# A change to a kernel

A Trainium2 kernel in raw Bass. Each change is traced through the code before it is run; then its result is given, and at the end why.

## The inputs

The reference program's inputs, by name, type and shape:

~~~text
x: float32 [4, 128, 128, 128]
L0_conv_ln0_g: float32 [128]
L0_conv_ln0_b: float32 [128]
L0_conv_ln1_g: float32 [128]
L0_conv_ln1_b: float32 [128]
L0_conv_ln2_g: float32 [128]
L0_conv_ln2_b: float32 [128]
L0_conv_W_out: float32 [128, 128]
L0_conv_W_whiten: float32 [128, 128]
L0_conv_W_key: float32 [512, 128]
L0_conv_W_recep: float32 [128, 128]
L0_conv_W_value: float32 [128, 512]
L0_ffn_router_w: float32 [128, 8]
L0_ffn_router_b: float32 [8]
L0_ffn_expert_w: float32 [8, 128, 128]
L0_ffn_expert_b: float32 [8, 128]
~~~

## The kernel

This version passes the check below. Parts that the changes do not touch are left out, as marked.

~~~python
from contextlib import ExitStack
import concourse.bass as bass
from concourse import mybir
P = 128
TILES = 4
TOKENS = TILES * P
SLOTS = 2
ACT = mybir.ActivationFunctionType
ALU = mybir.AluOpType
F32 = mybir.dt.float32
F32R = mybir.dt.float32r
U32 = mybir.dt.uint32
EPS_CHANNEL = 1e-6
EPS = 1e-5
DEPTH = 5
FIRST_LOOPED = 6
def metaformer_layer(
    nc: bass.Bass,
    x: bass.AP,
    ln0_g: bass.AP,
    ln0_b: bass.AP,
    ln1_g: bass.AP,
# ... lines 23 to 36 left out
):
    B, C, H, W = x.shape
    HID = w_key_t.shape[1]
    HB = HID // P
    E = router_w.shape[1]
    HALF = E // 2
    PER_IMAGE = H * W // TOKENS
    GROUPS = B * PER_IMAGE
    CHUNKS = 2 * TILES
# ... lines 46 to 49 left out
    with ExitStack() as ctx:
        def sb(name, shape, dt=F32):
            return ctx.enter_context(nc.sbuf_tensor(name, shape, dt))
        def sem(name):
            return ctx.enter_context(nc.semaphore(name))
        bank = [ctx.enter_context(nc.psum_tensor(f"bank{i}", [P, TOKENS], F32)) for i in range(8)]
        turn_a, turn_b, token_sum = bank[0], bank[1], bank[2]
        hidden = [bank[3], bank[4], bank[3], bank[4]]
        expert_ring = [bank[5], bank[6], bank[7], bank[2]]
        def tiled(t):
            return t[:].rearrange("p (t c) -> p t c", t=TILES)
        ident = sb("ident", [P, P])
        over_c = sb("over_c", [P, P])
        less_over_c = sb("less_over_c", [P, P])
        minus_half = sb("minus_half", [P, TILES])
        expert_ids = sb("expert_ids", [P, 2, E])
        g0_row = sb("g0_row", [P, C])
        b0_row = sb("b0_row", [P, C])
        cols = sb("cols", [P, 5])
        g1_col, b1_col, g2_col, b2_col, b2_less_g2 = (cols[:, i:i + 1] for i in range(5))
        wout = sb("wout", [P, C])
# ... lines 71 to 75 left out
        rout_hi = sb("rout_hi", [P, E], F32R)
        rout_lo = sb("rout_lo", [P, E], F32R)
# ... lines 78 to 88 left out
        x_tok = sb("x_tok", [P, SLOTS, TILES, C])
        bn = sb("bn", [P, 4, TILES, 6])
        gap = sb("gap", [P, 4, TILES])
        gap_square = sb("gap_square", [P, 4, TILES])
        both = sb("both", [P, 4, TILES, 2])
        moment = sb("moment", [P, 4, TILES])
        var_eps = sb("var_eps", [P, 4, TILES])
        neg_mean = sb("neg_mean", [P, 4, TILES])
        rstd = sb("rstd", [P, 4, TILES])
        shift = sb("shift", [P, 4, TILES])
        centred = sb("centred", [P, TILES, C])
        t0 = sb("t0", [P, TILES, C])
        z1 = sb("z1", [P, TILES, C])
        silu = sb("silu", [P, TOKENS])
        t1 = sb("t1", [P, TILES, C])
        carried = sb("carried", [P, SLOTS, TILES, C])
        z2 = sb("z2", [P, TILES, C])
# ... lines 106 to 111 left out
        x1 = sb("x1", [P, SLOTS, TILES, C])
        z3 = sb("z3", [P, TILES, C])
        z3_hi = sb("z3_hi", [P, TOKENS], F32R)
        z3_lo = sb("z3_lo", [P, TOKENS], F32R)
# ... lines 116 to 118 left out
        logit_gap = sb("logit_gap", [P, TILES])
        gap_tanh = sb("gap_tanh", [P, TILES])
        top_prob = sb("top_prob", [P, TILES, 2])
        one_hot = sb("one_hot", [P, TILES, 2, E])
        gates = sb("gates", [P, TILES, E])
# ... lines 124 to 127 left out
        weights_loaded, prep_pe, prep_dve, prep_pool = (sem(n) for n in ("weights_loaded", "prep_pe", "prep_dve", "prep_pool"))
        x_loaded = [sem(f"x_loaded{i}") for i in range(SLOTS)]
        y_stored = [sem(f"y_stored{i}") for i in range(SLOTS)]
        x_turned, z1_turned, z2_turned, z3_turned = (sem(n) for n in ("x_turned", "z1_turned", "z2_turned", "z3_turned"))
        att_done, recep_done, value_done, router_done, y_turned = (
            sem(n) for n in ("att_done", "recep_done", "value_done", "router_done", "y_turned"))
        key_done = sem("key_done")
        experts_done = sem("experts_done")
        x_tok_ready, z1_ready, silu_ready, z2_ready, z2_hi_ready = (
            sem(n) for n in ("x_tok_ready", "z1_ready", "silu_ready", "z2_ready", "z2_hi_ready"))
        relu_ready, squared_ready = sem("relu_ready"), sem("squared_ready")
        gate_ready, z3_ready, z3_hi_ready, gap_tanh_ready, y_ready = (
            sem(n) for n in ("gate_ready", "z3_ready", "z3_hi_ready", "gap_tanh_ready", "y_ready"))
        bn_ready, gap_ready, both_ready, gap_square_ready, moment_ready, neg_mean_ready, var_eps_ready = (
            [sem(f"{n}{i}_ready") for i in range(4)] for n in ("bn", "gap", "both", "gap_square", "moment", "neg_mean", "var_eps"))
        centred_ready, t0_ready, t1_ready, carried_ready, z2_lo_ready = (
            sem(n) for n in ("centred_ready", "t0_ready", "t1_ready", "carried_ready", "z2_lo_ready"))
        gated_kv_ready, x1_ready, z3_lo_ready = (sem(n) for n in ("gated_kv_ready", "x1_ready", "z3_lo_ready"))
        top_logit_ready, top_index_ready, logit_gap_ready, top_id_ready, top_prob_ready, one_hot_ready, one_hot_weighted, gates_ready = (
            sem(n) for n in ("top_logit_ready", "top_index_ready", "logit_gap_ready", "top_id_ready", "top_prob_ready",
                             "one_hot_ready", "one_hot_weighted", "gates_ready"))
        weighted_ready = sem("weighted_ready")
        rstd_ready, shift_ready = ([sem(f"{n}{i}_ready") for i in range(4)] for n in ("rstd", "shift"))
        half_sum_ready, quarter_sum_ready = sem("half_sum_ready"), sem("quarter_sum_ready")
        def count(g, per=1, extra=0):
            return (g + 1) * per + extra
        def live(g):
            return 0 <= g < GROUPS if isinstance(g, int) else True
        def wait_for(eng, semaphore, g, per=1, extra=0):
            if live(g):
                eng.wait_ge(semaphore, count(g, per, extra))
        def wait_first(eng, *choices):
            for semaphore, g, per, extra in choices:
                if live(g):
                    eng.wait_ge(semaphore, count(g, per, extra))
                    return
        def run_steps(eng, step):
            for s in range(FIRST_LOOPED):
                step(s, s % 2)
            with eng.Fori(FIRST_LOOPED // 2, last_looped // 2) as pair:
                for k in range(2):
                    step(pair * 2 + k, k)
            for s in range(last_looped, GROUPS + DEPTH):
                step(s, s % 2)
# ... lines 172 to 189 left out
            def step(s, k):
                g = s - 5
                if live(g):
                    wait_for(sp, y_ready, g)
                    sp.dma_start(out_groups[:, g // PER_IMAGE, g % PER_IMAGE, :], y_out[:, 1 - k, :]).then_inc(y_stored[1 - k], 16)
                g = s + 2
                if live(g):
                    wait_for(sp, x_turned, s)
                    sp.dma_start(x_in[:, k, :], x_groups[:, g // PER_IMAGE, g % PER_IMAGE, :]).then_inc(x_loaded[k], 16)
# ... lines 199 to 208 left out
        def _(pe):
            def split_product(dst, lhs_hi, lhs_lo, rhs_hi, rhs_lo):
                pe.matmul(dst, lhs_hi, rhs_hi, start=True, stop=False)
                pe.matmul(dst, lhs_hi, rhs_lo, start=False, stop=False)
                return pe.matmul(dst, lhs_lo, rhs_hi, start=False, stop=True)
# ... lines 214 to 223 left out
                pe.matmul(bank[1 + h][:], over_c[0:1, :], exp_bias[:, part], start=False, stop=True)
            pe.matmul(bank[7][:, 0:E], less_over_c[:], raw_rout[:], start=True, stop=False)
            pe.matmul(bank[7][:, 0:E], over_c[0:1, :], rout_bias[:], start=False, stop=True).then_inc(prep_pe, 1)
            pe.wait_ge(prep_dve, 9)
            def turn(dst, src_tile, done):
                for t in range(TILES):
                    last = pe.transpose(dst[:, t * P:(t + 1) * P], src_tile(t), ident[:])
                last.then_inc(done, 1)
            def step(s, k):
                g = s - 2
                if live(g):
                    wait_for(pe, z2_ready, g)
                    wait_for(pe, z3_lo_ready, s - 4)
                    turn(turn_a, lambda t: z2[:, t, :], z2_turned)
                g = s
                if live(g):
                    pe.wait_ge(x_loaded[k], load_count(g, k))
                    wait_for(pe, silu_ready, s - 1)
                    turn(turn_b, lambda t: x_in[:, k, t * P:(t + 1) * P], x_turned)
                g = s - 1
                if live(g):
                    wait_for(pe, silu_ready, g)
                    wait_for(pe, weighted_ready, s - 5, CHUNKS)
                    for t in range(TILES):
                        last = pe.matmul(token_sum[:, t * C:(t + 1) * C], silu[:, t * P:(t + 1) * P], wout[:], start=True, stop=True)
                    last.then_inc(att_done, 1)
                g = s - 5
                if live(g):
                    wait_for(pe, quarter_sum_ready, g, TILES)
                    wait_first(pe, (z2_lo_ready, s - 2, 1, 0), (z3_lo_ready, s - 4, 1, 0))
                    for t in range(TILES):
                        dst = turn_a[:, t * P:(t + 1) * P]
                        pe.matmul(dst, x1[:, 1 - k, t, :], ident[:], is_transpose=True, start=True, stop=False)
                        pe.matmul(dst, quarter_sum[:, t, 0, :], ident[:], is_transpose=True, start=False, stop=False)
                        last = pe.matmul(dst, quarter_sum[:, t, 1, :], ident[:], is_transpose=True, start=False, stop=True)
                    last.then_inc(y_turned, 1)
                g = s - 4
                if live(g):
                    wait_for(pe, z3_lo_ready, g)
                    wait_first(pe, (x_tok_ready, s, 1, 0), (silu_ready, s - 1, 1, 0))
                    for t in range(TILES):
                        tok = slice(t * P, (t + 1) * P)
                        last = split_product(turn_b[:, t * E:(t + 1) * E], z3_hi[:, tok], z3_lo[:, tok], rout_hi[:], rout_lo[:])
                    last.then_inc(router_done, 1)
                g = s - 3
                if live(g):
                    wait_for(pe, squared_ready, g, HB)
# ... lines 271 to 277 left out
                if live(g):
                    wait_for(pe, z2_lo_ready, g)
                    for j in range(HB):
                        if j < 2:
                            wait_for(pe, relu_ready, g - 1, HB)
                        else:
                            eng_wait = count(g - 1, HB, j - 1)
                            pe.wait_ge(relu_ready, eng_wait)
                        cut = slice(j * P, (j + 1) * P)
                        split_product(hidden[j][:], mix_hi[:, cut], mix_lo[:, cut], z2_hi[:], z2_lo[:]).then_inc(key_done, 1)
                    wait_for(pe, y_ready, s - 5)
                    for t in range(TILES):
                        tok = slice(t * P, (t + 1) * P)
                        last = split_product(turn_a[:, t * C:(t + 1) * C], z2_hi[:, tok], z2_lo[:, tok], mix_hi[:, HID:], mix_lo[:, HID:])
                    last.then_inc(recep_done, 1)
                g = s - 4
                if live(g):
                    for c in range(CHUNKS):
                        t, h = divmod(c, 2)
                        if c == 3:
                            wait_first(pe, (gated_kv_ready, s - 3, 1, 0), (weighted_ready, g - 1, CHUNKS, 0))
# ... lines 299 to 302 left out
                        tok, cut = slice(t * P, (t + 1) * P), slice(h * TOKENS, (h + 1) * TOKENS)
                        split_product(expert_ring[c % 4][:], z3_hi[:, tok], z3_lo[:, tok], exp_hi[:, cut], exp_lo[:, cut]
                                      ).then_inc(experts_done, 1)
                g = s - 3
                if live(g):
                    wait_for(pe, z3_ready, g)
                    wait_first(pe, (gate_ready, s - 2, 1, 0), (y_ready, s - 5, 1, 0))
                    turn(turn_a, lambda t: z3[:, t, :], z3_turned)
                g = s
                if live(g):
                    wait_for(pe, z1_ready, g)
                    wait_for(pe, top_index_ready, s - 4)
                    turn(turn_b, lambda t: z1[:, t, :], z1_turned)
            run_steps(pe, step)
        @block.scalar
        def _(act):
            def normalise(dst, src, ln, g, ready):
                wait_for(act, shift_ready[ln], g)
                for t in range(TILES):
                    last = act.activation(dst[:, t, :], src[:, t, :], ACT.Identity,
                                          bias=shift[:, ln, t:t + 1], scale=rstd[:, ln, t:t + 1])
                last.then_inc(ready, 1)
            act.wait_ge(weights_loaded, 16 * N_LOADS)
            def step(s, k):
                g = s - 2
                if live(g):
                    wait_for(act, z2_turned, g)
                    wait_for(act, recep_done, g - 1)
                    act.activation(z2_hi[:], turn_a[:], ACT.Identity, bias=1.0).then_inc(z2_hi_ready, 1)
                g = s
                if live(g):
                    wait_for(act, x_turned, g)
                    wait_for(act, carried_ready, g - 2)
                    act.activation(x_tok[:, k, :, :], tiled(turn_b), ACT.Copy).then_inc(x_tok_ready, 1)
                g = s - 5
                if live(g):
                    wait_for(act, y_turned, g)
                    if live(g - 2):
                        act.wait_ge(y_stored[1 - k], load_count(g - 2, 1 - k))
                    act.activation(y_out[:, 1 - k, :], turn_a[:], ACT.Copy).then_inc(y_ready, 1)
                g = s - 4
                if live(g):
                    wait_for(act, logit_gap_ready, g)
                    act.activation(gap_tanh[:], logit_gap[:], ACT.Tanh, scale=0.5).then_inc(gap_tanh_ready, 1)
                g = s - 1
                if live(g):
                    wait_for(act, z2_turned, g - 1)
                    normalise(z2, t1, 2, g, z2_ready)
                g = s - 2
                if live(g):
                    for j in range(HB):
                        act.wait_ge(key_done, count(g - 1, HB, j + 1))
                        act.activation(relu[:, j % 2, :], hidden[j][:], ACT.Relu).then_inc(relu_ready, 1)
                        if j == 0:
                            wait_for(act, value_done, g - 1)
                        act.wait_ge(relu_ready, count(g - 1, HB, j + 1))
                        act.activation(squared[:, j, :], relu[:, j % 2, :], ACT.Square).then_inc(squared_ready, 1)
                    wait_for(act, recep_done, g)
                    wait_for(act, gated_kv_ready, g - 1)
                    act.activation(gate_tanh[:], tiled(turn_a), ACT.Tanh, scale=0.5).then_inc(gate_ready, 1)
                g = s
                if live(g):
                    wait_for(act, z1_turned, g - 1)
                    normalise(z1, t0, 1, g, z1_ready)
                g = s - 3
                if live(g):
                    wait_for(act, z3_turned, g - 1)
                    normalise(z3, x1[:, 1 - k], 3, g, z3_ready)
                    wait_for(act, z3_turned, g)
                    wait_for(act, experts_done, g - 1, CHUNKS)
                    act.activation(z3_hi[:], turn_a[:], ACT.Identity, bias=1.0).then_inc(z3_hi_ready, 1)
                g = s
                if live(g):
                    wait_for(act, z1_turned, g)
                    wait_for(act, att_done, g - 1)
                    act.activation(silu[:], turn_b[:], ACT.Silu, bias=b1_col, scale=g1_col).then_inc(silu_ready, 1)
            run_steps(act, step)
        @block.vector
        def _(dve):
# ... lines 382 to 405 left out
            dve.wait_ge(prep_dve, 8)
            dve.tensor_tensor(exp_lo[:], full[:], exp_hi[:].bitcast(F32), ALU.subtract)
            dve.tensor_tensor(rout_lo[:], full_rout[:], rout_hi[:].bitcast(F32), ALU.subtract).then_inc(prep_dve, 1)
            dve.wait_ge(prep_pool, 2)
            def statistics(src, ln, g, factor=1.0, eps=EPS):
                for t in range(TILES):
                    last = dve.bn_stats(bn[:, ln, t, :], src[:, t, :])
                last.then_inc(bn_ready[ln], 1)
                dve.wait_ge(bn_ready[ln], count(g))
                dve.tensor_tensor(gap[:, ln, :], bn[:, ln, :, 1], bn[:, ln, :, 4], ALU.subtract).then_inc(gap_ready[ln], 1)
                dve.tensor_tensor(both[:, ln, :, :], bn[:, ln, :, 1:3], bn[:, ln, :, 4:6], ALU.add).then_inc(both_ready[ln], 1)
                dve.wait_ge(gap_ready[ln], count(g))
                dve.tensor_tensor(gap_square[:, ln, :], gap[:, ln, :], gap[:, ln, :], ALU.mult).then_inc(gap_square_ready[ln], 1)
                dve.wait_ge(both_ready[ln], count(g))
                wait_for(dve, shift_ready[ln] if ln else rstd_ready[ln], g - 1)
                dve.tensor_scalar(neg_mean[:, ln, :], both[:, ln, :, 0], -0.5, None, ALU.mult).then_inc(neg_mean_ready[ln], 1)
                dve.wait_ge(gap_square_ready[ln], count(g))
                dve.scalar_tensor_tensor(moment[:, ln, :], gap_square[:, ln, :], C / 4.0, both[:, ln, :, 1], ALU.mult, ALU.add
                                         ).then_inc(moment_ready[ln], 1)
                dve.wait_ge(moment_ready[ln], count(g))
                dve.tensor_scalar(var_eps[:, ln, :], moment[:, ln, :], factor / C, eps, ALU.mult, ALU.add
                                  ).then_inc(var_eps_ready[ln], 1)
            def step(s, k):
                g = s - 2
                if live(g):
                    wait_for(dve, z2_hi_ready, g)
                    wait_for(dve, recep_done, g - 1)
                    dve.scalar_tensor_tensor(z2_lo[:], turn_a[:], 1.0, z2_hi[:].bitcast(F32), ALU.add, ALU.subtract
                                             ).then_inc(z2_lo_ready, 1)
                g = s
                if live(g):
                    wait_for(dve, x_tok_ready, g)
                    statistics(x_tok[:, k], 0, g, 1.0 + EPS, EPS * EPS_CHANNEL)
                g = s - 1
                if live(g):
                    wait_for(dve, att_done, g)
                    wait_for(dve, z2_ready, g - 1)
                    dve.tensor_tensor(t1[:], tiled(token_sum), t0[:], ALU.add).then_inc(t1_ready, 1)
                    dve.wait_ge(t1_ready, count(g))
                    statistics(t1, 2, g)
                g = s
                if live(g):
                    dve.wait_ge(neg_mean_ready[0], count(g))
                    wait_for(dve, router_done, s - 4)
                    for t in range(TILES):
                        last = dve.scalar_tensor_tensor(centred[:, t, :], x_tok[:, k, t, :], neg_mean[:, 0, t:t + 1], g0_row[:],
                                                        ALU.add, ALU.mult)
                    last.then_inc(centred_ready, 1)
                g = s - 4
                if live(g):
# ... lines 456 to 463 left out
                    for t in range(TILES):
                        last = dve.max_index(top_index[:, t, :], top_logit[:, t, :], turn_b[:, t * E:(t + 1) * E])
                    last.then_inc(top_index_ready, 1)
                    dve.wait_ge(top_index_ready, count(g))
                    dve.tensor_copy(top_id[:], top_index[:, :, 0:2]).then_inc(top_id_ready, 1)
                    wait_for(dve, gap_tanh_ready, g)
                    dve.tensor_scalar(top_prob[:, :, 0], gap_tanh[:], -0.5, 0.5, ALU.mult, ALU.add)
                    dve.tensor_scalar(top_prob[:, :, 1], gap_tanh[:], 0.5, 0.5, ALU.mult, ALU.add).then_inc(top_prob_ready, 1)
                    dve.wait_ge(top_id_ready, count(g))
                    for j in range(2):
                        last = dve.tensor_tensor(one_hot[:, :, j, :], expert_ids[:, 0:1, :].to_broadcast([P, TILES, E]),
                                                 top_id[:, :, j:j + 1].to_broadcast([P, TILES, E]), ALU.is_equal)
                    last.then_inc(one_hot_ready, 1)
                    dve.wait_ge(top_prob_ready, count(g))
                    dve.wait_ge(one_hot_ready, count(g))
                    dve.tensor_tensor(one_hot[:], one_hot[:], top_prob[:].unsqueeze(3).to_broadcast([P, TILES, 2, E]), ALU.mult
                                      ).then_inc(one_hot_weighted, 1)
                    dve.wait_ge(one_hot_weighted, count(g))
                    dve.tensor_tensor(gates[:], one_hot[:, :, 0, :], one_hot[:, :, 1, :], ALU.add).then_inc(gates_ready, 1)
                g = s
                if live(g):
                    dve.wait_ge(centred_ready, count(g))
                    wait_for(dve, rstd_ready[0], g)
                    wait_for(dve, z1_ready, g - 1)
                    for t in range(TILES):
                        last = dve.scalar_tensor_tensor(t0[:, t, :], centred[:, t, :], rstd[:, 0, t:t + 1], b0_row[:],
                                                        ALU.mult, ALU.add)
                    last.then_inc(t0_ready, 1)
                    dve.wait_ge(t0_ready, count(g))
                    statistics(t0, 1, g)
                g = s - 3
                if live(g):
                    wait_for(dve, value_done, g)
                    wait_for(dve, gate_ready, g)
                    dve.scalar_tensor_tensor(gated_kv[:], gate_tanh[:], 1.0, tiled(token_sum), ALU.add, ALU.mult
                                             ).then_inc(gated_kv_ready, 1)
                    dve.wait_ge(gated_kv_ready, count(g))
                    dve.wait_ge(carried_ready, count(g))
                    wait_for(dve, y_turned, g - 2)
                    dve.tensor_tensor(x1[:, 1 - k], gated_kv[:], carried[:, 1 - k], ALU.add).then_inc(x1_ready, 1)
                    dve.wait_ge(x1_ready, count(g))
                    statistics(x1[:, 1 - k], 3, g)
                g = s - 1
                if live(g):
                    dve.scalar_tensor_tensor(carried[:, 1 - k], t1[:], 2.0, x_tok[:, 1 - k], ALU.mult, ALU.add
                                             ).then_inc(carried_ready, 1)
                g = s - 4
                if live(g):
                    dve.wait_ge(gates_ready, count(g))
# ... lines 513 to 522 left out
                g = s - 3
                if live(g):
                    wait_for(dve, z3_hi_ready, g)
                    dve.scalar_tensor_tensor(z3_lo[:], turn_a[:], 1.0, z3_hi[:].bitcast(F32), ALU.add, ALU.subtract
                                             ).then_inc(z3_lo_ready, 1)
            run_steps(dve, step)
        @block.gpsimd
        def _(pool):
            pool.memset(over_c[:], 1.0 / C)
            pool.memset(less_over_c[:], -1.0 / C).then_inc(prep_pool, 1)
            for e in range(E):
                pool.memset(expert_ids[:, :, e:e + 1], float(e))
            pool.memset(minus_half[:], -0.5).then_inc(prep_pool, 1)
            pool.wait_ge(prep_pool, 2)
            def inverse_std(ln, g):
                pool.wait_ge(var_eps_ready[ln], count(g))
                if ln == 0:
                    wait_for(pool, t0_ready, g - 1)
                elif ln == 1:
                    wait_for(pool, z1_ready, g - 1)
                elif ln == 2:
                    wait_for(pool, z2_ready, g - 1)
                else:
                    wait_for(pool, z3_ready, g - 1)
                pool.tensor_tensor(rstd[:, ln, :], var_eps[:, ln, :], minus_half[:], ALU.pow).then_inc(rstd_ready[ln], 1)
                if ln:
                    pool.wait_ge(neg_mean_ready[ln], count(g))
                    pool.wait_ge(rstd_ready[ln], count(g))
                    pool.tensor_tensor(shift[:, ln, :], neg_mean[:, ln, :], rstd[:, ln, :], ALU.mult).then_inc(shift_ready[ln], 1)
            def step(s, k):
                if live(s):
                    inverse_std(0, s)
                if live(s - 1):
                    inverse_std(2, s - 1)
                if live(s):
                    inverse_std(1, s)
                if live(s - 3):
                    inverse_std(3, s - 3)
                g = s - 4
                if live(g):
                    for t in range(TILES):
                        pool.wait_ge(weighted_ready, count(g - 1, CHUNKS, 2 * t + 2))
                        first = 2 * t % 4
                        if t >= 2 or live(g - 1):
                            pool.wait_ge(quarter_sum_ready, count(g - 1, TILES, t - 1))
                        halves = half_sum[:, t % 2]
                        pool.tensor_tensor(halves, weighted[:, first], weighted[:, first + 1], ALU.add).then_inc(half_sum_ready, 1)
                        if t == 0:
                            wait_for(pool, y_turned, g - 1)
                        pool.wait_ge(half_sum_ready, count(g - 1, TILES, t + 1))
                        pool.tensor_tensor(quarter_sum[:, t], halves[:, 0:2 * C].rearrange("p (e c) -> p e c", e=2),
                                           halves[:, 2 * C:].rearrange("p (e c) -> p e c", e=2), ALU.add
                                           ).then_inc(quarter_sum_ready, 1)
            run_steps(pool, step)
N_LOADS = 16
def load_count(g, k):
    return (g // 2 + 1) * 16 if isinstance(g, int) else (g - k + 2) * 8
def kernel(**inputs):
# ... lines 581 to 600 left out
    args = [nc.dram_tensor(n, a.shape, mybir.dt.from_np(a.dtype), kind="ExternalInput").ap() for n, a in arrays.items()]
    args.append(nc.dram_tensor("out", arrays["in_x"].shape, F32, kind="ExternalOutput").ap())
# ... lines 603 to 606 left out
~~~

## The check

Each version is built for the chip and then run in the instruction-level simulator with its race detector on. The run must end, and the outputs must be finite and agree with the reference within bounds. A version can fail by a data race, a semaphore race, a deadlock, NaN or inf, wrong values, a read of memory that it has not written, or a refusal by the build. The simulator fills memory that was never written with NaN and refuses most reads of bytes that still belong to an earlier tile.

## Change 1, to the kernel above

~~~diff
--- before.py
+++ after.py
@@ -14,6 +14,9 @@
 EPS = 1e-5
 DEPTH = 5
 FIRST_LOOPED = 6
+X, T1, T0, X1 = range(4)
+EARLY, LATE = 0, 1
+Z1_TURN, Z3_TURN = 5, 7
 def metaformer_layer(
     nc: bass.Bass,
     x: bass.AP,
@@ -61,7 +64,8 @@
         ident = sb("ident", [P, P])
         over_c = sb("over_c", [P, P])
         less_over_c = sb("less_over_c", [P, P])
-        minus_half = sb("minus_half", [P, TILES])
+        minus_half = sb("minus_half", [P, 2, TILES])
+        eps_rows = sb("eps_rows", [P, 4, TILES])
         expert_ids = sb("expert_ids", [P, 2, E])
         g0_row = sb("g0_row", [P, C])
         b0_row = sb("b0_row", [P, C])
@@ -91,7 +95,7 @@
         gap = sb("gap", [P, 4, TILES])
         gap_square = sb("gap_square", [P, 4, TILES])
         both = sb("both", [P, 4, TILES, 2])
-        moment = sb("moment", [P, 4, TILES])
+        within = sb("within", [P, 4, TILES])
         var_eps = sb("var_eps", [P, 4, TILES])
         neg_mean = sb("neg_mean", [P, 4, TILES])
         rstd = sb("rstd", [P, 4, TILES])
@@ -138,16 +142,18 @@
         relu_ready, squared_ready = sem("relu_ready"), sem("squared_ready")
         gate_ready, z3_ready, z3_hi_ready, gap_tanh_ready, y_ready = (
             sem(n) for n in ("gate_ready", "z3_ready", "z3_hi_ready", "gap_tanh_ready", "y_ready"))
-        bn_ready, gap_ready, both_ready, gap_square_ready, moment_ready, neg_mean_ready, var_eps_ready = (
-            [sem(f"{n}{i}_ready") for i in range(4)] for n in ("bn", "gap", "both", "gap_square", "moment", "neg_mean", "var_eps"))
-        centred_ready, t0_ready, t1_ready, carried_ready, z2_lo_ready = (
-            sem(n) for n in ("centred_ready", "t0_ready", "t1_ready", "carried_ready", "z2_lo_ready"))
+        bn_ready, both_ready, within_ready, var_eps_ready = (
+            [sem(f"{n}_{when}_ready") for when in ("early", "late")] for n in ("bn", "both", "within", "var_eps"))
+        centred_ready, t0_ready, t1_ready, z2_lo_ready = (
+            sem(n) for n in ("centred_ready", "t0_ready", "t1_ready", "z2_lo_ready"))
         gated_kv_ready, x1_ready, z3_lo_ready = (sem(n) for n in ("gated_kv_ready", "x1_ready", "z3_lo_ready"))
         top_logit_ready, top_index_ready, logit_gap_ready, top_id_ready, top_prob_ready, one_hot_ready, one_hot_weighted, gates_ready = (
             sem(n) for n in ("top_logit_ready", "top_index_ready", "logit_gap_ready", "top_id_ready", "top_prob_ready",
                              "one_hot_ready", "one_hot_weighted", "gates_ready"))
         weighted_ready = sem("weighted_ready")
-        rstd_ready, shift_ready = ([sem(f"{n}{i}_ready") for i in range(4)] for n in ("rstd", "shift"))
+        rstd_ready, shift_ready = (
+            [sem(f"{n}_{when}_ready") for when in ("early", "late")] for n in ("rstd", "shift"))
+        carried_ready = sem("carried_ready")
         half_sum_ready, quarter_sum_ready = sem("half_sum_ready"), sem("quarter_sum_ready")
         def count(g, per=1, extra=0):
             return (g + 1) * per + extra
@@ -224,7 +230,7 @@
                 pe.matmul(bank[1 + h][:], over_c[0:1, :], exp_bias[:, part], start=False, stop=True)
             pe.matmul(bank[7][:, 0:E], less_over_c[:], raw_rout[:], start=True, stop=False)
             pe.matmul(bank[7][:, 0:E], over_c[0:1, :], rout_bias[:], start=False, stop=True).then_inc(prep_pe, 1)
-            pe.wait_ge(prep_dve, 9)
+            pe.wait_ge(prep_dve, 10)
             def turn(dst, src_tile, done):
                 for t in range(TILES):
                     last = pe.transpose(dst[:, t * P:(t + 1) * P], src_tile(t), ident[:])
@@ -233,12 +239,12 @@
                 g = s - 2
                 if live(g):
                     wait_for(pe, z2_ready, g)
-                    wait_for(pe, z3_lo_ready, s - 4)
+                    wait_for(pe, gate_ready, s - 3)
                     turn(turn_a, lambda t: z2[:, t, :], z2_turned)
                 g = s
                 if live(g):
                     pe.wait_ge(x_loaded[k], load_count(g, k))
-                    wait_for(pe, silu_ready, s - 1)
+                    wait_for(pe, top_index_ready, s - 5)
                     turn(turn_b, lambda t: x_in[:, k, t * P:(t + 1) * P], x_turned)
                 g = s - 1
                 if live(g):
@@ -247,24 +253,24 @@
                     for t in range(TILES):
                         last = pe.matmul(token_sum[:, t * C:(t + 1) * C], silu[:, t * P:(t + 1) * P], wout[:], start=True, stop=True)
                     last.then_inc(att_done, 1)
+                g = s - 4
+                if live(g):
+                    wait_for(pe, z3_lo_ready, g)
+                    wait_for(pe, x_tok_ready, s)
+                    for t in range(TILES):
+                        tok = slice(t * P, (t + 1) * P)
+                        last = split_product(turn_b[:, t * E:(t + 1) * E], z3_hi[:, tok], z3_lo[:, tok], rout_hi[:], rout_lo[:])
+                    last.then_inc(router_done, 1)
                 g = s - 5
                 if live(g):
                     wait_for(pe, quarter_sum_ready, g, TILES)
-                    wait_first(pe, (z2_lo_ready, s - 2, 1, 0), (z3_lo_ready, s - 4, 1, 0))
+                    wait_first(pe, (z2_lo_ready, s - 2, 1, 0), (gate_ready, s - 3, 1, 0))
                     for t in range(TILES):
                         dst = turn_a[:, t * P:(t + 1) * P]
                         pe.matmul(dst, x1[:, 1 - k, t, :], ident[:], is_transpose=True, start=True, stop=False)
                         pe.matmul(dst, quarter_sum[:, t, 0, :], ident[:], is_transpose=True, start=False, stop=False)
                         last = pe.matmul(dst, quarter_sum[:, t, 1, :], ident[:], is_transpose=True, start=False, stop=True)
                     last.then_inc(y_turned, 1)
-                g = s - 4
-                if live(g):
-                    wait_for(pe, z3_lo_ready, g)
-                    wait_first(pe, (x_tok_ready, s, 1, 0), (silu_ready, s - 1, 1, 0))
-                    for t in range(TILES):
-                        tok = slice(t * P, (t + 1) * P)
-                        last = split_product(turn_b[:, t * E:(t + 1) * E], z3_hi[:, tok], z3_lo[:, tok], rout_hi[:], rout_lo[:])
-                    last.then_inc(router_done, 1)
                 g = s - 3
                 if live(g):
                     wait_for(pe, squared_ready, g, HB)
@@ -278,11 +284,12 @@
                 if live(g):
                     wait_for(pe, z2_lo_ready, g)
                     for j in range(HB):
-                        if j < 2:
-                            wait_for(pe, relu_ready, g - 1, HB)
+                        if j == 0:
+                            wait_for(pe, z3_lo_ready, s - 4)
+                        elif j == 1:
+                            wait_for(pe, silu_ready, s - 1)
                         else:
-                            eng_wait = count(g - 1, HB, j - 1)
-                            pe.wait_ge(relu_ready, eng_wait)
+                            pe.wait_ge(relu_ready, count(g - 1, HB, j - 1))
                         cut = slice(j * P, (j + 1) * P)
                         split_product(hidden[j][:], mix_hi[:, cut], mix_lo[:, cut], z2_hi[:], z2_lo[:]).then_inc(key_done, 1)
                     wait_for(pe, y_ready, s - 5)
@@ -290,9 +297,9 @@
                         tok = slice(t * P, (t + 1) * P)
                         last = split_product(turn_a[:, t * C:(t + 1) * C], z2_hi[:, tok], z2_lo[:, tok], mix_hi[:, HID:], mix_lo[:, HID:])
                     last.then_inc(recep_done, 1)
-                g = s - 4
-                if live(g):
-                    for c in range(CHUNKS):
+                for c in range(CHUNKS):
+                    g = s - 4
+                    if live(g):
                         t, h = divmod(c, 2)
                         if c == 3:
                             wait_first(pe, (gated_kv_ready, s - 3, 1, 0), (weighted_ready, g - 1, CHUNKS, 0))
@@ -303,24 +310,21 @@
                         tok, cut = slice(t * P, (t + 1) * P), slice(h * TOKENS, (h + 1) * TOKENS)
                         split_product(expert_ring[c % 4][:], z3_hi[:, tok], z3_lo[:, tok], exp_hi[:, cut], exp_lo[:, cut]
                                       ).then_inc(experts_done, 1)
-                g = s - 3
-                if live(g):
-                    wait_for(pe, z3_ready, g)
-                    wait_first(pe, (gate_ready, s - 2, 1, 0), (y_ready, s - 5, 1, 0))
-                    turn(turn_a, lambda t: z3[:, t, :], z3_turned)
-                g = s
-                if live(g):
-                    wait_for(pe, z1_ready, g)
-                    wait_for(pe, top_index_ready, s - 4)
-                    turn(turn_b, lambda t: z1[:, t, :], z1_turned)
+                    if c == Z1_TURN and live(s):
+                        wait_for(pe, z1_ready, s)
+                        wait_for(pe, relu_ready, s - 2, HB)
+                        turn(hidden[1], lambda t: z1[:, t, :], z1_turned)
+                    if c == Z3_TURN and live(s - 3):
+                        wait_for(pe, z3_ready, s - 3)
+                        wait_for(pe, relu_ready, s - 2, HB)
+                        turn(hidden[0], lambda t: z3[:, t, :], z3_turned)
             run_steps(pe, step)
         @block.scalar
         def _(act):
-            def normalise(dst, src, ln, g, ready):
-                wait_for(act, shift_ready[ln], g)
+            def normalise(dst, src, row, ready):
                 for t in range(TILES):
                     last = act.activation(dst[:, t, :], src[:, t, :], ACT.Identity,
-                                          bias=shift[:, ln, t:t + 1], scale=rstd[:, ln, t:t + 1])
+                                          bias=shift[:, row, t:t + 1], scale=rstd[:, row, t:t + 1])
                 last.then_inc(ready, 1)
             act.wait_ge(weights_loaded, 16 * N_LOADS)
             def step(s, k):
@@ -334,20 +338,21 @@
                     wait_for(act, x_turned, g)
                     wait_for(act, carried_ready, g - 2)
                     act.activation(x_tok[:, k, :, :], tiled(turn_b), ACT.Copy).then_inc(x_tok_ready, 1)
+                g = s - 4
+                if live(g):
+                    wait_for(act, logit_gap_ready, g)
+                    act.activation(gap_tanh[:], logit_gap[:], ACT.Tanh, scale=0.5).then_inc(gap_tanh_ready, 1)
                 g = s - 5
                 if live(g):
                     wait_for(act, y_turned, g)
                     if live(g - 2):
                         act.wait_ge(y_stored[1 - k], load_count(g - 2, 1 - k))
                     act.activation(y_out[:, 1 - k, :], turn_a[:], ACT.Copy).then_inc(y_ready, 1)
-                g = s - 4
-                if live(g):
-                    wait_for(act, logit_gap_ready, g)
-                    act.activation(gap_tanh[:], logit_gap[:], ACT.Tanh, scale=0.5).then_inc(gap_tanh_ready, 1)
                 g = s - 1
                 if live(g):
+                    act.wait_ge(shift_ready[EARLY], count(s))
                     wait_for(act, z2_turned, g - 1)
-                    normalise(z2, t1, 2, g, z2_ready)
+                    normalise(z2, t1, T1, z2_ready)
                 g = s - 2
                 if live(g):
                     for j in range(HB):
@@ -362,20 +367,24 @@
                     act.activation(gate_tanh[:], tiled(turn_a), ACT.Tanh, scale=0.5).then_inc(gate_ready, 1)
                 g = s
                 if live(g):
+                    act.wait_ge(shift_ready[LATE], count(s))
                     wait_for(act, z1_turned, g - 1)
-                    normalise(z1, t0, 1, g, z1_ready)
+                    normalise(z1, t0, T0, z1_ready)
                 g = s - 3
                 if live(g):
+                    act.wait_ge(shift_ready[LATE], count(s))
                     wait_for(act, z3_turned, g - 1)
-                    normalise(z3, x1[:, 1 - k], 3, g, z3_ready)
+                    normalise(z3, x1[:, 1 - k], X1, z3_ready)
+                g = s
+                if live(g):
+                    wait_for(act, z1_turned, g)
+                    wait_for(act, att_done, g - 1)
+                    act.activation(silu[:], hidden[1][:], ACT.Silu, bias=b1_col, scale=g1_col).then_inc(silu_ready, 1)
+                g = s - 3
+                if live(g):
                     wait_for(act, z3_turned, g)
                     wait_for(act, experts_done, g - 1, CHUNKS)
-                    act.activation(z3_hi[:], turn_a[:], ACT.Identity, bias=1.0).then_inc(z3_hi_ready, 1)
-                g = s
-                if live(g):
-                    wait_for(act, z1_turned, g)
-                    wait_for(act, att_done, g - 1)
-                    act.activation(silu[:], turn_b[:], ACT.Silu, bias=b1_col, scale=g1_col).then_inc(silu_ready, 1)
+                    act.activation(z3_hi[:], hidden[0][:], ACT.Identity, bias=1.0).then_inc(z3_hi_ready, 1)
             run_steps(act, step)
         @block.vector
         def _(dve):
@@ -406,25 +415,30 @@
             dve.wait_ge(prep_dve, 8)
             dve.tensor_tensor(exp_lo[:], full[:], exp_hi[:].bitcast(F32), ALU.subtract)
             dve.tensor_tensor(rout_lo[:], full_rout[:], rout_hi[:].bitcast(F32), ALU.subtract).then_inc(prep_dve, 1)
+            dve.tensor_scalar(g0_row[:], g0_row[:], 2.0 * (1.0 + EPS) ** -0.5, None, ALU.mult)
+            dve.tensor_scalar(b0_row[:], b0_row[:], 2.0, None, ALU.mult)
+            dve.tensor_scalar(wout[:], wout[:], 2.0, None, ALU.mult).then_inc(prep_dve, 1)
+            dve.wait_ge(prep_dve, 10)
             dve.wait_ge(prep_pool, 2)
-            def statistics(src, ln, g, factor=1.0, eps=EPS):
+            def tile_statistics(src, row):
                 for t in range(TILES):
-                    last = dve.bn_stats(bn[:, ln, t, :], src[:, t, :])
-                last.then_inc(bn_ready[ln], 1)
-                dve.wait_ge(bn_ready[ln], count(g))
-                dve.tensor_tensor(gap[:, ln, :], bn[:, ln, :, 1], bn[:, ln, :, 4], ALU.subtract).then_inc(gap_ready[ln], 1)
-                dve.tensor_tensor(both[:, ln, :, :], bn[:, ln, :, 1:3], bn[:, ln, :, 4:6], ALU.add).then_inc(both_ready[ln], 1)
-                dve.wait_ge(gap_ready[ln], count(g))
-                dve.tensor_tensor(gap_square[:, ln, :], gap[:, ln, :], gap[:, ln, :], ALU.mult).then_inc(gap_square_ready[ln], 1)
-                dve.wait_ge(both_ready[ln], count(g))
-                wait_for(dve, shift_ready[ln] if ln else rstd_ready[ln], g - 1)
-                dve.tensor_scalar(neg_mean[:, ln, :], both[:, ln, :, 0], -0.5, None, ALU.mult).then_inc(neg_mean_ready[ln], 1)
-                dve.wait_ge(gap_square_ready[ln], count(g))
-                dve.scalar_tensor_tensor(moment[:, ln, :], gap_square[:, ln, :], C / 4.0, both[:, ln, :, 1], ALU.mult, ALU.add
-                                         ).then_inc(moment_ready[ln], 1)
-                dve.wait_ge(moment_ready[ln], count(g))
-                dve.tensor_scalar(var_eps[:, ln, :], moment[:, ln, :], factor / C, eps, ALU.mult, ALU.add
-                                  ).then_inc(var_eps_ready[ln], 1)
+                    last = dve.bn_stats(bn[:, row, t, :], src[:, t, :])
+                return last
+            def statistics(s, when, lo, hi):
+                rows = slice(lo, hi)
+                dve.wait_ge(bn_ready[when], count(s))
+                dve.tensor_tensor(gap[:, rows], bn[:, rows, :, 1], bn[:, rows, :, 4], ALU.subtract)
+                dve.tensor_tensor(both[:, rows], bn[:, rows, :, 1:3], bn[:, rows, :, 4:6], ALU.add).then_inc(both_ready[when], 1)
+                dve.wait_ge(both_ready[when], count(s))
+                dve.tensor_tensor(gap_square[:, rows], gap[:, rows], gap[:, rows], ALU.mult)
+                if not isinstance(s, int) or s > 0:
+                    dve.wait_ge(shift_ready[when], count(s - 1))
+                dve.tensor_scalar(neg_mean[:, rows], both[:, rows, :, 0], -0.5, None, ALU.mult)
+                dve.scalar_tensor_tensor(within[:, rows], both[:, rows, :, 1], 1.0 / C, eps_rows[:, rows], ALU.mult, ALU.add
+                                         ).then_inc(within_ready[when], 1)
+                dve.wait_ge(within_ready[when], count(s))
+                dve.scalar_tensor_tensor(var_eps[:, rows], gap_square[:, rows], 0.25, within[:, rows], ALU.mult, ALU.add
+                                         ).then_inc(var_eps_ready[when], 1)
             def step(s, k):
                 g = s - 2
                 if live(g):
@@ -432,23 +446,26 @@
                     wait_for(dve, recep_done, g - 1)
                     dve.scalar_tensor_tensor(z2_lo[:], turn_a[:], 1.0, z2_hi[:].bitcast(F32), ALU.add, ALU.subtract
                                              ).then_inc(z2_lo_ready, 1)
-                g = s
-                if live(g):
-                    wait_for(dve, x_tok_ready, g)
-                    statistics(x_tok[:, k], 0, g, 1.0 + EPS, EPS * EPS_CHANNEL)
+                if live(s):
+                    wait_for(dve, x_tok_ready, s)
+                    last = tile_statistics(x_tok[:, k], X)
                 g = s - 1
                 if live(g):
                     wait_for(dve, att_done, g)
                     wait_for(dve, z2_ready, g - 1)
+                    wait_for(dve, carried_ready, g - 1)
                     dve.tensor_tensor(t1[:], tiled(token_sum), t0[:], ALU.add).then_inc(t1_ready, 1)
                     dve.wait_ge(t1_ready, count(g))
-                    statistics(t1, 2, g)
+                    last = tile_statistics(t1, T1)
+                if live(s) or live(s - 1):
+                    last.then_inc(bn_ready[EARLY], 1)
+                    statistics(s, EARLY, X if live(s) else T1, T1 + 1 if live(s - 1) else T1)
                 g = s
                 if live(g):
-                    dve.wait_ge(neg_mean_ready[0], count(g))
+                    dve.wait_ge(within_ready[EARLY], count(s))
                     wait_for(dve, router_done, s - 4)
                     for t in range(TILES):
-                        last = dve.scalar_tensor_tensor(centred[:, t, :], x_tok[:, k, t, :], neg_mean[:, 0, t:t + 1], g0_row[:],
+                        last = dve.scalar_tensor_tensor(centred[:, t, :], x_tok[:, k, t, :], neg_mean[:, X, t:t + 1], g0_row[:],
                                                         ALU.add, ALU.mult)
                     last.then_inc(centred_ready, 1)
                 g = s - 4
@@ -464,6 +481,17 @@
                     for t in range(TILES):
                         last = dve.max_index(top_index[:, t, :], top_logit[:, t, :], turn_b[:, t * E:(t + 1) * E])
                     last.then_inc(top_index_ready, 1)
+                g = s
+                if live(g):
+                    dve.wait_ge(centred_ready, count(g))
+                    dve.wait_ge(rstd_ready[EARLY], count(s))
+                    wait_for(dve, z1_ready, g - 1)
+                    for t in range(TILES):
+                        last = dve.scalar_tensor_tensor(t0[:, t, :], centred[:, t, :], rstd[:, X, t:t + 1], b0_row[:],
+                                                        ALU.mult, ALU.add)
+                    last.then_inc(t0_ready, 1)
+                g = s - 4
+                if live(g):
                     dve.wait_ge(top_index_ready, count(g))
                     dve.tensor_copy(top_id[:], top_index[:, :, 0:2]).then_inc(top_id_ready, 1)
                     wait_for(dve, gap_tanh_ready, g)
@@ -474,39 +502,33 @@
                         last = dve.tensor_tensor(one_hot[:, :, j, :], expert_ids[:, 0:1, :].to_broadcast([P, TILES, E]),
                                                  top_id[:, :, j:j + 1].to_broadcast([P, TILES, E]), ALU.is_equal)
                     last.then_inc(one_hot_ready, 1)
+                if live(s):
+                    dve.wait_ge(t0_ready, count(s))
+                    last_late = tile_statistics(t0, T0)
+                if live(g):
                     dve.wait_ge(top_prob_ready, count(g))
                     dve.wait_ge(one_hot_ready, count(g))
                     dve.tensor_tensor(one_hot[:], one_hot[:], top_prob[:].unsqueeze(3).to_broadcast([P, TILES, 2, E]), ALU.mult
                                       ).then_inc(one_hot_weighted, 1)
-                    dve.wait_ge(one_hot_weighted, count(g))
-                    dve.tensor_tensor(gates[:], one_hot[:, :, 0, :], one_hot[:, :, 1, :], ALU.add).then_inc(gates_ready, 1)
-                g = s
-                if live(g):
-                    dve.wait_ge(centred_ready, count(g))
-                    wait_for(dve, rstd_ready[0], g)
-                    wait_for(dve, z1_ready, g - 1)
-                    for t in range(TILES):
-                        last = dve.scalar_tensor_tensor(t0[:, t, :], centred[:, t, :], rstd[:, 0, t:t + 1], b0_row[:],
-                                                        ALU.mult, ALU.add)
-                    last.then_inc(t0_ready, 1)
-                    dve.wait_ge(t0_ready, count(g))
-                    statistics(t0, 1, g)
                 g = s - 3
                 if live(g):
                     wait_for(dve, value_done, g)
                     wait_for(dve, gate_ready, g)
                     dve.scalar_tensor_tensor(gated_kv[:], gate_tanh[:], 1.0, tiled(token_sum), ALU.add, ALU.mult
                                              ).then_inc(gated_kv_ready, 1)
+                if live(s - 4):
+                    dve.wait_ge(one_hot_weighted, count(s - 4))
+                    dve.tensor_tensor(gates[:], one_hot[:, :, 0, :], one_hot[:, :, 1, :], ALU.add).then_inc(gates_ready, 1)
+                if live(g):
                     dve.wait_ge(gated_kv_ready, count(g))
                     dve.wait_ge(carried_ready, count(g))
                     wait_for(dve, y_turned, g - 2)
                     dve.tensor_tensor(x1[:, 1 - k], gated_kv[:], carried[:, 1 - k], ALU.add).then_inc(x1_ready, 1)
                     dve.wait_ge(x1_ready, count(g))
-                    statistics(x1[:, 1 - k], 3, g)
-                g = s - 1
-                if live(g):
-                    dve.scalar_tensor_tensor(carried[:, 1 - k], t1[:], 2.0, x_tok[:, 1 - k], ALU.mult, ALU.add
-                                             ).then_inc(carried_ready, 1)
+                    last_late = tile_statistics(x1[:, 1 - k], X1)
+                if live(s) or live(s - 3):
+                    last_late.then_inc(bn_ready[LATE], 1)
+                    statistics(s, LATE, T0 if live(s) else X1, X1 + 1 if live(s - 3) else X1)
                 g = s - 4
                 if live(g):
                     dve.wait_ge(gates_ready, count(g))
@@ -523,7 +545,7 @@
                 g = s - 3
                 if live(g):
                     wait_for(dve, z3_hi_ready, g)
-                    dve.scalar_tensor_tensor(z3_lo[:], turn_a[:], 1.0, z3_hi[:].bitcast(F32), ALU.add, ALU.subtract
+                    dve.scalar_tensor_tensor(z3_lo[:], hidden[0][:], 1.0, z3_hi[:].bitcast(F32), ALU.add, ALU.subtract
                                              ).then_inc(z3_lo_ready, 1)
             run_steps(dve, step)
         @block.gpsimd
@@ -532,32 +554,28 @@
             pool.memset(less_over_c[:], -1.0 / C).then_inc(prep_pool, 1)
             for e in range(E):
                 pool.memset(expert_ids[:, :, e:e + 1], float(e))
+            for row, eps in ((X, EPS * EPS_CHANNEL / (1.0 + EPS)), (T1, 4 * EPS), (T0, 4 * EPS), (X1, EPS)):
+                pool.memset(eps_rows[:, row, :], eps)
             pool.memset(minus_half[:], -0.5).then_inc(prep_pool, 1)
             pool.wait_ge(prep_pool, 2)
-            def inverse_std(ln, g):
-                pool.wait_ge(var_eps_ready[ln], count(g))
-                if ln == 0:
-                    wait_for(pool, t0_ready, g - 1)
-                elif ln == 1:
-                    wait_for(pool, z1_ready, g - 1)
-                elif ln == 2:
-                    wait_for(pool, z2_ready, g - 1)
-                else:
-                    wait_for(pool, z3_ready, g - 1)
-                pool.tensor_tensor(rstd[:, ln, :], var_eps[:, ln, :], minus_half[:], ALU.pow).then_inc(rstd_ready[ln], 1)
-                if ln:
-                    pool.wait_ge(neg_mean_ready[ln], count(g))
-                    pool.wait_ge(rstd_ready[ln], count(g))
-                    pool.tensor_tensor(shift[:, ln, :], neg_mean[:, ln, :], rstd[:, ln, :], ALU.mult).then_inc(shift_ready[ln], 1)
+            def inverse_std(s, when, lo, hi, *last_readers):
+                rows = slice(lo, hi)
+                pool.wait_ge(var_eps_ready[when], count(s))
+                for semaphore, g in last_readers:
+                    wait_for(pool, semaphore, g)
+                pool.tensor_tensor(rstd[:, rows], var_eps[:, rows], minus_half[:, 0:hi - lo], ALU.pow).then_inc(rstd_ready[when], 1)
+                pool.wait_ge(rstd_ready[when], count(s))
+                pool.tensor_tensor(shift[:, rows], neg_mean[:, rows], rstd[:, rows], ALU.mult).then_inc(shift_ready[when], 1)
             def step(s, k):
-                if live(s):
-                    inverse_std(0, s)
-                if live(s - 1):
-                    inverse_std(2, s - 1)
-                if live(s):
-                    inverse_std(1, s)
-                if live(s - 3):
-                    inverse_std(3, s - 3)
+                if live(s) or live(s - 1):
+                    inverse_std(s, EARLY, X if live(s) else T1, T1 + 1 if live(s - 1) else T1, (t0_ready, s - 1), (z2_ready, s - 2))
+                g = s - 1
+                if live(g):
+                    wait_for(pool, t1_ready, g)
+                    wait_for(pool, x1_ready, g - 2)
+                    pool.tensor_tensor(carried[:, 1 - k], t1[:], x_tok[:, 1 - k], ALU.add).then_inc(carried_ready, 1)
+                if live(s) or live(s - 3):
+                    inverse_std(s, LATE, T0 if live(s) else X1, X1 + 1 if live(s - 3) else X1, (z1_ready, s - 1), (z3_ready, s - 4))
                 g = s - 4
                 if live(g):
                     for t in range(TILES):
~~~

### Trace

1. The hunks, in order:
   - Constants X, T1, T0, X1 = 0..3, EARLY/LATE, turn positions 5 and 7.
   - `minus_half` widened, `eps_rows` added, `moment` becomes `within`.
   - Statistics semaphores become two per kind. `carried_ready` moves to pool.
   - PE waits `prep_dve` 10. The z2 turn waits `gate_ready` s-3. The x turn waits `top_index_ready` s-5.
   - PE router (bank 1) moves ahead of the y turn (bank 0). The second choice of the y turn's `wait_first` becomes `gate_ready`.
   - Key j=0 and j=1 get new waits. The z1 turn goes to bank 4 and the z3 turn to bank 3, inside the expert loop.
   - Act: `gap_tanh` moves ahead of the y copy, silu ahead of `z3_hi`, and both read banks 4 and 3.
   - DVE: g0, b0 and wout are scaled, statistics batched, blocks interleaved.
   - Pool: `eps_rows`, batched `inverse_std`, `carried`.

2. Arithmetic. Row X gives 2(1+EPS)^-0.5 · (var + EPS·EPS_CHANNEL/(1+EPS))^-0.5, which is 2/sqrt((1+EPS)var + EPS·EPS_CHANNEL), twice the old t0 scale. With b0 and wout doubled, t0 and t1 are doubled. Their eps is 4·EPS, so the normalised values are unchanged. `carried` = t1 + x_tok equals the old 2·t1 + x_tok. `var_eps` = 0.25·gap² + (M2 sum)/C + eps matches the old moment. Values hold.

3. Counts. EARLY increments once for s = 0..GROUPS, LATE once for s = 0..GROUPS+2, so `count(s)` = s+1 fits each. At s=0 the `shift_ready` wait is skipped. At s=GROUPS `last` is the T1 statistic. `last_late` is X1's when only s-3 is live. In the middle of that DVE region g is still s-4, so the `one_hot` multiply is right.

4. Statistics hazards. `gap` carries no increment, but `both` follows on the strict-FIFO Vector queue and its increment is waited on before `gap_square`. `gap_square` and `neg_mean` stand ahead of `within`, which is waited on. `neg_mean` and `var_eps` are overwritten only after `shift_ready[when]` of s-1, pool's last read. `rstd` and `shift` rewrites wait for `t0_ready` s-1 and `z2_ready` s-2, or `z1_ready` s-1 and `z3_ready` s-4.

5. `carried` on pool. It reads t1 after `t1_ready`. The next t1 write waits for `carried_ready` g-1. The slot rewrite waits for `x1_ready` of s-3, the last reader of slot 1-k. `x_tok[k]` is refilled after `carried_ready` g-2, which follows `centred` through `t1_ready`. Operands are all SBUF, legal for GpSimd.

6. Bank 4. At step s key j=1 waits `silu_ready` s-1, and the z1 turn of s-1 had waited for all relus of s-3. At s=GROUPS+1 there was no z1 turn in step GROUPS, but its z3 turn waits `relu_ready(GROUPS-2, HB)`, so relu j=3 is covered. The z1 turn itself follows `silu_ready` s-1, taken at att.

7. Bank 3. Key j=0 waits `z3_lo_ready` s-4. For s=3 that is not live, yet the z1 turn of step 2 waited for all relus of group 0. For the z3 turn at GROUPS+2, the router earlier in the step waits `z3_lo_ready` GROUPS-2. Closed.

8. Bank 1. The x turn of s=1..4 has no live `top_index_ready`; the z1 turn of s-1 waited `z1_ready`, downstream of the x_tok copy. The router lost the y turn's `quarter_sum_ready` ahead of it, so at s=GROUPS+1 what covers max_index of GROUPS-4? `z3_lo_ready(GROUPS-3)` is issued last in DVE step GROUPS, behind that max_index. Closed.

9. Cycles. The z1 turn at c=5 needs `z1_ready`, hence LATE statistics, hence x1(s-3), hence value, gate and `y_turned` s-5, all issued by PE before the expert loop. Chunks 4 and up need the weighting that DVE issues after LATE statistics. Act's `gap_tanh` needs `logit_gap`, fed by the router now ahead of the y turn. No cycle shows.

10. Bank 0 in steady state. The z2 turn follows `gate_ready` s-3. The y turn follows `z2_lo_ready` s-2, whose `z2_hi` stands behind the y copy of step s-1 on Act's FIFO. Recep follows `y_ready` s-5. Good. Now the tail, where PE's y turn overwrites what Act's y copy of s-6 reads:
   - s=GROUPS+2: `gate_ready(GROUPS-1)` comes from Act step GROUPS+1, behind its y copy. Covered.
   - s=GROUPS+3: neither `wait_first` choice is live, but the router waits `z3_lo_ready(GROUPS-1)`, fed by `z3_hi` in Act step GROUPS+2, behind the y copy of GROUPS-3. Covered.
   - s=GROUPS+4: only g=GROUPS-1 is live. `wait_first` has s-2=GROUPS+2 and s-3=GROUPS+1, neither live, so nothing is emitted. Only `quarter_sum_ready(GROUPS-1, TILES)` remains.

11. Does that wait imply the y copy of GROUPS-2 in Act step GROUPS+3? The chain backwards is quarter_sum, half_sum, `weighted_ready`, gates, top_prob, `gap_tanh_ready(GROUPS-1)`. Formerly `gap_tanh` of that step stood behind the y copy, so FIFO order carried the copy into the chain. Now `gap_tanh` is issued first, and the y copy after it. In Act step GROUPS+3 nothing else is live behind the copy: s-3=GROUPS is dead, so no z3 or `z3_hi`.

12. Other routes. Pool waits `y_turned` g-1, which is PE's own increment and not Act's read. `y_ready` is waited on by SP, and by PE only in the recep block with s-2 live. PE in step GROUPS+3 runs router, y turn and experts; its printed waits include no Act instruction after the copy. Parts of kernel and step are left out (weighted block, some chunk waits); the printed lines give no edge from `y_ready` to PE.

13. Result: `pe.matmul(dst, x1[:, 1 - k, t, :], ...)` of step GROUPS+4 writes bank 0 while `act.activation(y_out[:, 1 - k, :], turn_a[:], ACT.Copy)` of group GROUPS-2 may still read it. The Trainium skill's PSUM page says engines are to be guarded per bank and quadrant, and that different engines there collide. In time the copy probably ends long before, so values could come out right; a detector that follows ordering edges would report the pair.

14. Weighing: no other fault was found in steps 2 to 9. The unordered pair on bank 0 in the last step is the first expected failure, a data race. The remaining doubt is an edge in unprinted lines, or a detector that looks only at actual overlap.

Verdict before the run: it fails with a data race (chance of passing: 24 in 100).

### Result

The version failed with a data race.

~~~text
PsumBankConflict: PSUM bank conflict (core 0): PE WRITE(bank0) and the earlier Activation READ(bank0) both use PSUM bank 0, partitions 0-31, and nothing orders them: the earlier instruction is Activation instruction #3455 and engine PE is only synchronized with Activation instructions through #3454.
Prior Instruction I-1809 : ACT Activation wait:S[y_stored0]>=1008 out=[dt.float32@y_out_set:[[1024, 128], [1, 512]]] in=[dt.float32@bank0_set:[[512, 128], [1, 512]], 0, 1, 0] func=ActivationFunctionType.Copy  update:S[y_ready]++1
Current Instruction I-1318 :  PE Matmult wait:S[quarter_sum_ready]>=512 out=[dt.float32@bank0_set:[[512, 128], [1, 128]]] in=[dt.float32@ident_set:[[128, 128], [1, 128]], dt.float32@x1_set+512:[[1024, 128], [1, 128]]] start_tensor_calc=True stop_tensor_calc=False is_transpose=True tile_size=(128, 128) tile_position=(0, 0) 
~~~

## Trying a fix

Steps 10 to 13 found it. `quarter_sum_ready` 512 makes GROUPS 128, so I-1318 is step 132's first y transpose; `y_stored0` 1008 dates I-1809, `y_out` of group 126, to Act step 131. PE needs `y_ready` of s-6 where neither existing choice is live.

~~~diff
--- before.py
+++ after.py
@@ -265,5 +265,5 @@
                 if live(g):
                     wait_for(pe, quarter_sum_ready, g, TILES)
-                    wait_first(pe, (z2_lo_ready, s - 2, 1, 0), (gate_ready, s - 3, 1, 0))
+                    wait_first(pe, (z2_lo_ready, s - 2, 1, 0), (gate_ready, s - 3, 1, 0), (y_ready, s - 6, 1, 0))
                     for t in range(TILES):
                         dst = turn_a[:, t * P:(t + 1) * P]
~~~

The third choice acts only in steps 131 and 132, waiting for `y_ready` 126 and 127. Each copy needs only the previous step's `y_turned`, so no cycle arises, and the next `y_ready` increment follows the `y_turned` issued after the wait. The new gate order of `gap_tanh` stays. The failure came in the last step, so little simulation remains; the main risk is wrong values in the rescaled arithmetic, which step 2 found sound. Chance of passing: 91 in 100.

The patched version passed the check.

The check passed with the missing edge in place, so the patch cures the fault and keeps the new `gap_tanh` order; it was not run on a chip. In step 131 the wait is redundant, since the router's `z3_lo_ready` already covers that copy. "Each copy needs only the previous step's `y_turned`" is false: `act.wait_ge(y_stored[1 - k], ...)` also gates it, without forming a cycle.

## Why change 1 failed

The rule is that two accesses by different engines to the same PSUM bank and 32-partition quadrant need an ordering edge between them; here PE's write had none from Act's earlier read. The message reports the missing edge, and the Trainium skill's PSUM page gives the rule by bank and quadrant. Act's strict FIFO with the copy ahead of `gap_tanh` supplied that edge before. A chip would meet the fault if the copy were held back far enough, for instance by `y_stored`, to overlap the y turn or come after it; this was not run.

The trace in hindsight. The verdict was right, and by the reported cause. Steps 10 and 11 decided it: no live choice at GROUPS+4, and `gap_tanh` now ahead of the copy. Steps 9, 11 and 12 leaned partly on left-out lines (weighting, some chunk waits); the failing result settles that those hold no edge from the copy to PE, and that the check reports missing order and not only overlap. Step 9 lists gate among what PE issues; `gate_ready` is incremented by Act, from PE's recep product of the step before, so its finding of no cycle is unchanged.

To carry over. When two instructions on one in-order engine swap places, list every semaphore chain that leaned on the later one to cover the earlier, and walk the last drain steps, where `wait_first` may find no live choice and emit no wait.
